# A change to a kernel

A Trainium2 kernel in raw Bass. Each change is traced through the code before it is run; then its result is given, and at the end why.

## The inputs

From the reference program:

~~~python
kernel_name = 'mk_cond_resid_d2_seqx_r4_6ac99e'
_drawn_inputs = setup_inputs
def setup_inputs(seed: int=0):
    np.random.seed(seed)
    _w = jnp.asarray
    def _rec_inputs():
        import jax
        import jax.numpy as jnp
        _rk = jax.random.key(seed)
        x = -0.000125 + 0.9999 * jax.random.normal(jax.random.fold_in(_rk, 1), (16, 256, 256), jnp.float32)
        _lenS = 256 - jax.random.randint(jax.random.fold_in(_rk, 7), (16,), 0, max(1, 256 // 4) + 1, jnp.int32)
        _lenS2 = 256 - jax.random.randint(jax.random.fold_in(_rk, 8), (16,), 0, max(1, 256 // 4) + 1, jnp.int32)
        cond_1024 = jax.random.uniform(jax.random.fold_in(_rk, 11), (16, 256), jnp.float32, 0.0, 0.999927)
        return (x, cond_1024)
    x, cond_1024 = _rec_inputs()
    def _L0_cond_setup():
        import jax, jax.numpy as jnp
        import numpy as np
        DT = 0.001
        key = jax.random.key(seed)
        k1, k2 = jax.random.split(key)
        inputs = jax.random.normal(k1, (16, 512, 256), dtype=jnp.float32)
        initial_state = jax.random.uniform(k2, (16, 256), dtype=jnp.float32)
        return {'inputs': inputs, 'initial_state': initial_state}
    _L0_cond_all = _L0_cond_setup()
    _L0_cond_in = {k: v for k, v in _L0_cond_all.items() if k in ()}
    del _L0_cond_all
    def _L1_cond_setup():
        import jax, jax.numpy as jnp
        import numpy as np
        D, HS, HE, E, K = (256, 512, 256, 8, 2)
        B, T = (4, 256)
        N_SHARED = 1
        key = jax.random.key(seed)
        ks = jax.random.split(key, 9)
        g = lambda k, shape, s: jax.random.normal(k, shape, jnp.float32) * s
        return {'x': g(ks[0], (B, T, D), 1.0), 't_emb': g(ks[1], (B, D), 1.0), 'router_W': g(ks[2], (2 * D, E), 0.01), 'router_bias': jnp.zeros((E,), jnp.float32), 'w1': g(ks[3], (D, HS), 0.02), 'w3': g(ks[4], (D, HS), 0.02), 'w2': g(ks[5], (HS, D), 0.02), 'W1e': g(ks[6], (E, D, HE), 0.02), 'W2e': g(ks[7], (E, HE, D), 0.02)}
    _L1_cond_all = _L1_cond_setup()
    _L1_cond_in = {k: v for k, v in _L1_cond_all.items() if k in ('router_W', 'router_bias', 'w1', 'w3', 'w2', 'W1e', 'W2e')}
    del _L1_cond_all
    return {'x': x, 'cond_1024': cond_1024, 'L1_cond_router_W': _L1_cond_in['router_W'], 'L1_cond_router_bias': _L1_cond_in['router_bias'], 'L1_cond_w1': _L1_cond_in['w1'], 'L1_cond_w3': _L1_cond_in['w3'], 'L1_cond_w2': _L1_cond_in['w2'], 'L1_cond_W1e': _L1_cond_in['W1e'], 'L1_cond_W2e': _L1_cond_in['W2e']}
def setup_inputs(seed=0):
    import zlib
    import numpy as np
    out = dict(_drawn_inputs(seed))
    spreads = {'L1_cond_router_bias': (0.0, 0.646)}
    factors = {'L1_cond_router_W': 5.024, 'L1_cond_W1e': 4.891, 'L1_cond_W2e': 4.037}
    for name, (base, spread) in spreads.items():
        noise = np.random.default_rng([zlib.crc32(name.encode()), seed]).standard_normal(out[name].shape)
        drawn = base * np.exp(spread * noise) if base else spread * noise
        out[name] = jnp.asarray(drawn.astype(out[name].dtype))
    for name, factor in factors.items():
        out[name] = (out[name] * factor).astype(out[name].dtype)
    return out
~~~

## The kernel

This version passes the check below. Parts that the changes do not touch are left out, as marked.

~~~python
import concourse.bass as bass
from concourse import mybir
from contextlib import ExitStack
P = 128
T = 256
GT = 512
HALVES = 2
CHUNK = 1024
def expert_tiles(tokens, experts):
    tiles = 2 * tokens // P + experts - 1
    return tiles + tiles % 2
def build_spiking_moe(nc, x_t, cond_t, router_w, router_b, w_all, out, x1_cols, x1_rows, y_rows):
    F32 = mybir.dt.float32
    F32R = mybir.dt.float32r
    I32 = mybir.dt.int32
# ... lines 16 to 19 left out
    CC, _, N = x_t.shape
    C = CC * P
    NB = cond_t.shape[2]
    E = router_b.shape[0]
    NG = N // GT
    HG = NG // HALVES
    BG = GT // T
    TT = GT // P
    NT = N // P
    HT = NT // HALVES
    SB = 4
    UP_S, DN_S, EXP = 0, 2 * CHUNK, 3 * CHUNK
    SHARED_CHUNKS = EXP // CHUNK
    NCHUNK = SHARED_CHUNKS + E
    TILES = expert_tiles(N // HALVES, E)
    STEPS = TILES // 2
    XR = 4
    PEEL = XR
    PAD = 6
    LOOPS = (STEPS - PEEL) // XR
    assert PEEL + LOOPS * XR == STEPS and LOOPS == HG and STEPS % 2 == 0
    UNITS = NT // 2
    DT = 0.001
# ... lines 43 to 48 stand in the diff
        def sb(name, shape, dt=F32):
            return ctx.enter_context(nc.sbuf_tensor(name, shape, dt))
        def sem(name):
            return ctx.enter_context(nc.semaphore(name))
        w_hi = sb("w_hi", [P, NCHUNK * CHUNK], F32R)
        w_lo = sb("w_lo", [P, NCHUNK * CHUNK], F32R)
        base = sb("base", [P, NT, C])
# ... lines 56 to 64 left out
        ident = sb("ident", [P, P])
# ... lines 66 to 72 stand in the diff
        front = sb("front", [P, 4, BG * (T + 1) + 2])
        W1 = BG * (T + 1)
        rates = front[:, 0, 0:BG * T].rearrange("p (b t) -> p b t", b=BG)
# ... lines 76 to 78 left out
        pot = front[:, 2, 0:W1].rearrange("p (b t) -> p b t", b=BG)
        spikes = front[:, 2, 0:BG * T].rearrange("p (b t) -> p b t", b=BG)
        pot_int = front[:, 3, 0:W1].rearrange("p (b t) -> p b t", b=BG).bitcast(I32)
        yv = [front[:, 2 * n:2 * n + 2, :].rearrange("p a b -> p (a b)")[:, 0:4 * C].rearrange(
# ... lines 83 to 89 stand in the diff
        hot_s = sb("hot_s", [P, 2, HT, E])
# ... lines 91 to 99 left out
        hot = sb("hot", [P, 2, HT, E])
        member = sb("member", [P, E, HT])
        prefix = sb("prefix", [P, E, HT])
        prefix_x = sb("prefix_x", [P, E, HT])
        n127 = sb("n127", [P, E], I32)
        n_tiles_i = sb("n_tiles_i", [P, E], I32)
        n_tiles = sb("n_tiles", [P, E])
# ... lines 107 to 123 stand in the diff
        exp_i = [sb(f"exp_i{h}", [1, TILES + 2 * PAD], I32) for h in range(HALVES)]
        g_col = sb("g_col", [P, 2 * XR], I32)
# ... lines 126 to 138 left out
        ps = [ctx.enter_context(nc.psum_tensor(f"ps{n}", [P, GT], F32)) for n in range(4)]
        ps_d = [ctx.enter_context(nc.psum_tensor(f"ps_d{n}", [P, GT], F32)) for n in range(2)]
        ps_r = ctx.enter_context(nc.psum_tensor("ps_r", [P, GT], F32))
        ps_t = ctx.enter_context(nc.psum_tensor("ps_t", [P, GT], F32))
        s_w = [sem(f"w_loaded{n}") for n in range(NCHUNK)]
        s_small = sem("small_loaded")
        s_const = sem("const_made")
# ... lines 146 to 151 left out
        s_x = [sem(f"x_loaded{c}") for c in range(CC)]
        s_front = sem("front_step")
# ... lines 154 to 158 left out
        s_xst = sem("x1_cols_stored")
        s_xre = sem("x1_cols_reloaded")
        s_xhi = sem("x_hi_made")
# ... lines 162 to 167 stand in the diff
        s_up = sem("up_done")
# ... lines 169 to 172 left out
        s_down = sem("down_done")
        s_base = sem("base_made")
        s_xg = [sem(f"rows_gathered{n}") for n in range(XR)]
        s_gcol = sem("gather_columns_copied")
# ... lines 177 to 189 left out
        s_cmid = sem("first_choice_added")
# ... lines 191 to 198 stand in the diff
        def hold(engine, name):
# ... lines 200 to 205 stand in the diff
            for s in range(PEEL):
# ... lines 207 to 216 left out
        def _(sp):
            def load_x(g, c):
                after(sp, s_front, (g - 1) * FRONT_STEPS + (c + 1) * FRONT_STEPS // CC if not (isinstance(g, int) and g == 0) else 0)
                hold(sp, "sp")
                sp.dma_start(x_in[:, c, :, :].rearrange("p b t -> p (b t)"),
                             x_t[c, :, bass.ds(g * GT, GT)]).then_inc(s_x[c], 16)
                sp.dma_start(init[:, c, :], cond_t[:, c, bass.ds(g * BG, BG)]).then_inc(s_x[c], 16)
            def store_cols(g):
                sp.wait_ge(s_front, (g + 1) * FRONT_STEPS)
                hold(sp, "sp")
                sp.dma_start(x1_cols[bass.ds(g - HG, 1), :, :].rearrange("a p n -> p (a n)"),
                             x1[:, :, :].rearrange("p c n -> p (c n)")).then_inc(s_xst, 16)
            def store_rows(g, h):
                sp.wait_ge(s_xev, 2 * (g + 1))
                hold(sp, "sp")
# ... lines 232 to 238 stand in the diff
                             x1_cols[bass.ds(g - HG, 1), :, :].rearrange("a p n -> p (a n)")).then_inc(s_xre, 16)
            def store_y(h, s, k):
                sp.wait_ge(s_ey, STEPS * h + s + 1)
                hold(sp, "sp")
                sp.dma_start(y_rows[h][bass.ds(s * 2 * P, 2 * P), :].rearrange("(u p) c -> p u c", p=P),
# ... lines 244 to 260 stand in the diff
                hold(sp, "sp")
                sp.dma_start(out[bass.ds(u * 2 * P, 2 * P), :].rearrange("(t p) c -> p t c", p=P),
                             base[:, bass.ds(u * 2, 2), :]).then_inc(s_out, 16)
            load_x(0, 0)
            sp.dma_start(rw[:, :, :], router_w).then_inc(s_small, 16)
# ... lines 266 to 272 stand in the diff
            load_x(1, 1)
            for g in range(HG):
                store_rows(g, 0)
                if g + 2 <= HG:
# ... lines 277 to 284 stand in the diff
            sp.wait_ge(s_out, 16 * UNITS)
        @block.gpsimd
        def _(pool):
            def load_w(k):
# ... lines 289 to 296 stand in the diff
            nc.gpsimd.memset(same_e[:, :, :], 1.0).then_inc(s_const, 1)
            for h in range(HALVES):
# ... lines 299 to 305 stand in the diff
                                    base=0, pattern=[[-1, P]], channel_multiplier=1).then_inc(s_const, 1)
            nc.gpsimd.affine_select(out=earlier[:, :], in_=earlier[:, :], compare_op=ALU.is_gt, fill=0.0,
                                    base=0, pattern=[[1, P]], channel_multiplier=-1).then_inc(s_const, 1)
            nc.gpsimd.memset(same_e[:, :, 0:1], 0.0).then_inc(s_const, 1)
            for k in range(NCHUNK):
# ... lines 311 to 315 left out
                else:
                    raw = w_raw_e[:, k % 2, :]
                    nc.gpsimd.tensor_copy(w_hi[:, cols], raw).then_inc(s_pw, 1)
                    pool.wait_ge(s_pw, k - SHARED_CHUNKS + 1)
# ... lines 320 to 325 stand in the diff
                        after(pool, s_xg[r], 2 * 16 * (STEPS // XR * h + turns(k, i, XR)))
                    hold(pool, "pool")
# ... lines 328 to 331 left out
                for u in range(2):
                    c = 2 * (k % XR) + u
# ... lines 334 to 341 stand in the diff
                                      ).then_inc(s_ccol, 1)
                pool.wait_ge(s_ccol, u + 1)
                hold(pool, "pool")
                for q in range(4):
# ... lines 346 to 381 stand in the diff
                if half == 0:
                    act_e.wait_ge(s_front, (g + 1) * FRONT_STEPS)
                else:
                    act_e.wait_ge(s_xre, 16 * (g - HG + 1))
                after(act_e, s_up, g * SB)
                after(act_e, s_xlo, g)
                nc.scalar.activation(x_hi[:, :, :], (x1 if half == 0 else x_re)[:, :, :], ACT.Copy).then_inc(s_xhi, 1)
            def copy_rows(g, r):
                act_e.wait_ge(s_xt, 2 * g + r + 1)
# ... lines 391 to 397 stand in the diff
                    nc.scalar.activation(act[:, b % 2, :], ps[2 * (b % 2)][:, :], ACT.Silu).then_inc(s_act, 1)
                    if g == 0 and b < 2:
                        copy_rows(0, b)
# ... lines 401 to 418 stand in the diff
                        nc.scalar.activation(xt_hi[k % 2].rearrange("p c s -> p (c s)"), ps[0][:, :],
                                             ACT.Copy).then_inc(s_exhi, 1)
# ... lines 421 to 424 left out
                    if 2 <= k <= STEPS + 1:
                        act_e.wait_ge(s_eht, S - 1)
                        after(act_e, s_edn, S - 3)
                        nc.scalar.activation(ht_hi[k % 2].rearrange("p c s -> p (c s)"), ps[2][:, :],
                                             ACT.Copy).then_inc(s_ehhi, 1)
                    if 3 <= k:
# ... lines 431 to 445 stand in the diff
            for g in range(HG - 1):
                shared(g, g + 1)
            shared(HG - 1, None, 0)
            act_e.wait_ge(s_down, HG * SB)
            act_e.wait_ge(s_hlo, HG * SB)
            act_e.wait_ge(s_wlo, SHARED_CHUNKS)
# ... lines 452 to 458 stand in the diff
            act_e.wait_ge(s_hlo, (HG + 2) * SB)
# ... lines 460 to 465 left out
        def _(dve):
            def front_steps(g, xst=None):
                n = FRONT_STEPS // CC
                def done(ins):
                    ins.then_inc(s_front, 1)
# ... lines 471 to 508 stand in the diff
                            if xst is None:
                                after(dve, s_xhi, g)
                                after(dve, s_xlo, g)
                            else:
                                dve.wait_ge(s_xst, 16 * xst)
# ... lines 514 to 521 stand in the diff
            def place_steps(h):
                n = [0]
                base_n = h * PLACE_STEPS
                def done(ins):
                    n[0] += 1
                    ins.then_inc(s_place, 1)
                def need_last():
                    dve.wait_ge(s_place, base_n + n[0])
# ... lines 530 to 541 left out
                def top_two():
# ... lines 543 to 556 left out
                    for k in range(2):
                        done(nc.vector.tensor_tensor(hot[:, k, :, :],
                                                     count[:, 0:E].unsqueeze(1).to_broadcast([P, HT, E]),
                                                     top_f[:, k, :].unsqueeze(2).to_broadcast([P, HT, E]),
                                                     ALU.is_equal))
                    need_last()
# ... lines 563 to 577 stand in the diff
                    need_last()
# ... lines 579 to 587 left out
                    done(nc.vector.tensor_tensor(gate_m[:, :, :], chosen[:, :, :],
                                                 recip_g[:, :].unsqueeze(1).to_broadcast([P, 2, HT]), ALU.mult))
# ... lines 590 to 595 stand in the diff
                    need_last()
# ... lines 597 to 622 left out
                    need_last()
# ... lines 624 to 650 stand in the diff
                            dve.wait_ge(s_base, 2 * (u // 2 + 1))
                        dve.wait_ge(s_yv[par], 4 * 16 * seen)
                    else:
                        dve.wait_ge(s_cmid, u + 1)
                    for t in range(2):
                        tile = base[:, bass.ds(2 * u + t, 1), :].rearrange("p a c -> p (a c)")
                        last = nc.vector.scalar_tensor_tensor(
                            tile, yv[par][:, 2 * t + k, :],
                            gate[:, k, bass.ds(2 * u + t, 1)],
                            tile, ALU.mult, ALU.add)
# ... lines 661 to 667 stand in the diff
                                        x_hi[:, :, :].bitcast(F32), ALU.subtract).then_inc(s_xlo, 1)
# ... lines 669 to 696 left out
            def spread(steps, shares):
                lists, at = [], 0
                for n in shares:
                    lists.append(steps[at:at + n])
                    at += n
                assert at >= len(steps)
                return lists
# ... lines 704 to 709 stand in the diff
# ... lines 710 to 712 left out
                    if 2 <= k <= STEPS + 1:
                        dve.wait_ge(s_ehhi, S - 1)
                        after(dve, s_edn, S - 3)
# ... lines 716 to 728 stand in the diff
# ... lines 729 to 735 left out
            for c in range(CC):
                nc.vector.tensor_tensor(cond_rw[:, c, :, :], cond[:, c, :].unsqueeze(2).to_broadcast([P, NB, E]),
                                        rw[:, CC + c, :].unsqueeze(1).to_broadcast([P, NB, E]),
                                        ALU.mult).then_inc(s_crw, 1)
            for f in fronts[FRONT_STEPS:lead]:
# ... lines 741 to 757 stand in the diff
                dve.wait_ge(s_yst[n], 2 * 16 * STEPS // 2)
# ... lines 759 to 764 left out
        def _(pe):
# ... lines 766 to 789 left out
            def logits(g, n):
                pe.wait_ge(s_front, (g + 1) * FRONT_STEPS)
                for t in range(TT):
                    for c in range(CC):
                        last = nc.tensor.matmul(ps_r[:, bass.ds(n * TT * E + t * E, E)], x1[:, c, t * P:(t + 1) * P],
                                                rw[:, c, :], start=(c == 0), stop=(c == CC - 1))
                last.then_inc(s_logit, 1)
            def to_rows(g, r):
                after(pe, s_xev, 2 * g + r)
                for t in range(2):
                    for c in range(CC):
                        n = (2 * r + t) * P
                        last = nc.tensor.transpose(ps_t[:, t * C + c * P:t * C + (c + 1) * P], x1[:, c, n:n + P],
                                                   ident[:, :])
                last.then_inc(s_xt, 1)
            def ranks(h):
                pe.wait_ge(s_place, h * PLACE_STEPS + PREFIX_STEP)
                dst = ps_r[:, HT * E:2 * HT * E]
                nc.tensor.matmul(dst, earlier[:, :], member[:, :, :].rearrange("p e t -> p (e t)"), start=True, stop=False)
                nc.tensor.matmul(dst, ones[:, 0:P], prefix_x[:, :, :].rearrange("p e t -> p (e t)"), start=False, stop=True)
                nc.tensor.matmul(ps_r[:, 2 * HT * E:2 * HT * E + E], ones[:, 0:P], prefix[:, :, HT - 1],
# ... lines 811 to 821 stand in the diff
                pe.wait_ge(s_crw, CC)
                for c in range(CC):
                    last = nc.tensor.matmul(ps_r[:, PS_COND:PS_COND + NB * E], ones[:, 0:P],
                                            cond_rw[:, c, :, :].rearrange("p b e -> p (b e)"),
                                            start=(c == 0), stop=(c == CC - 1))
                last.then_inc(s_cl, 1)
                pe.wait_ge(s_clc, 1)
            def shared(g, ahead=None, h=None):
                pe.wait_ge(s_xlo, g + 1)
# ... lines 831 to 836 stand in the diff
                    to_rows(0, 0)
                up(g, 1)
                if g == 0:
# ... lines 840 to 860 stand in the diff
                    pe.wait_ge(s_xg[k % XR], 2 * 16 * (STEPS // XR * h + turns(k, i, XR) + 1))
                    after(pe, s_exlo, S)
                    for u in range(2):
                        for c in range(CC):
                            last = nc.tensor.transpose(ps[0][:, c * 2 * P + u * P:c * 2 * P + (u + 1) * P],
# ... lines 866 to 881 left out
                def step(s, k, i):
# ... lines 883 to 890 stand in the diff
                        products(ps[1], xt_hi[(k - 1) % 2], xt_lo[(k - 1) % 2], 2 + k % 2, 0).then_inc(s_eup, 1)
                    if 2 <= k <= STEPS + 1:
# ... lines 893 to 899 left out
                        last.then_inc(s_eht, 1)
                    if 3 <= k:
# ... lines 902 to 912 stand in the diff
            for g in range(HG - 1):
                shared(g, g + 1)
            shared(HG - 1, None, 0)
# ... lines 916 to 923 stand in the diff
            shared(HG + 2)
            shared(HG + 3)
def kernel(**inputs):
# ... lines 927 to 932 left out
    CC = C // P
    N = B * seq
    w1, w3, w2 = f["L1_cond_w1"], f["L1_cond_w3"], f["L1_cond_w2"]
    w1e, w2e = f["L1_cond_W1e"], f["L1_cond_W2e"]
    E = w1e.shape[0]
# ... lines 938 to 961 left out
    slots = expert_tiles(N // HALVES, E) * P
# ... lines 963 to 966 left out
~~~

## The check

Each version is built for the chip and then run in the instruction-level simulator with its race detector on. The run must end, and the outputs must be finite and agree with the reference within bounds. A version can fail by a data race, a semaphore race, a deadlock, NaN or inf, wrong values, a read of memory that it has not written, or a refusal by the build. The simulator fills memory that was never written with NaN and refuses most reads of bytes that still belong to an earlier tile.

## Change 1, to the kernel above

~~~diff
--- before.py
+++ after.py
@@ -43,6 +43,8 @@
     PER_SPIKE = 999.99993896484375
     THIRD = 1.0 / 3.0
     PS_COND = 2 * HT * E
+    HOTS = 8
+    BATCHES = 2 * HT // HOTS
     INST = 2 * HT
     ctx = ExitStack()
     with ctx:
@@ -66,7 +68,7 @@
         earlier = sb("earlier", [P, P])
         count = sb("count", [P, P])
         same_e = sb("same_e", [P, E, HT])
-        ids = sb("ids", [P, 2, HT])
+        tok = sb("tok", [P, 2, HT])
         x_in = sb("x_in", [P, CC, BG, T])
         init = sb("init", [P, CC, BG])
         x1 = sb("x1", [P, CC, GT])
@@ -83,7 +85,7 @@
             "p (q c) -> p q c", q=4) for n in range(2)]
         logit = sb("logit", [P, HT, E])
         score = sb("score", [P, HT, E])
-        sel = sb("sel", [P, HT, E])
+        sel = logit
         top = sb("top", [P, HT, 8])
         top_i = sb("top_i", [P, HT, 8], U32)
         top_f = sb("top_f", [P, 2, HT])
@@ -107,17 +109,15 @@
         end_tile = sb("end_tile", [P, E])
         first_tile = sb("first_tile", [P, E])
         first_slot = sb("first_slot", [P, E])
-        slot_e = sb("slot_e", [P, E, HT])
+        slot_e = prefix_x
         slot_f = sb("slot_f", [P, INST])
         slot_i = [sb(f"slot_i{h}", [P, INST], I32) for h in range(HALVES)]
         lane_i = sb("lane_i", [P, INST], I32)
         tile_i = sb("tile_i", [P, INST], I32)
         lane_f = sb("lane_f", [P, INST])
         tile_f = sb("tile_f", [P, INST])
-        LR = 8
-        lane_hot = sb("lane_hot", [P, LR, P])
-        tile_hot = sb("tile_hot", [P, LR, TILES])
-        tok_2 = sb("tok_2", [P, TILES], I32)
+        lane_hot = sb("lane_hot", [P, 2, HOTS, P], F32R)
+        tile_hot = sb("tile_hot", [P, INST, TILES], F32R)
         tok_i = sb("tok_i", [P, TILES], I32)
         past_e = sb("past_e", [1, TILES, E])
         exp_f = sb("exp_f", [1, TILES])
@@ -162,6 +162,8 @@
         s_xlo = sem("x_lo_made")
         s_place = sem("place_step")
         s_ranks = sem("ranks_summed")
+        s_rate = sem("rates_made")
+        s_int = sem("potentials_rounded")
         s_hot = sem("lane_one_hots_made")
         s_thot = sem("tile_one_hots_made")
         s_used = sem("one_hots_used")
@@ -191,8 +193,8 @@
         s_comb = sem("unit_summed")
         s_out = sem("out_stored")
         s_held = {e: sem(f"held_{e}") for e in ("sp", "act", "dve", "pool", "pe")}
-        FRONT_STEPS = 22
-        LOGIT_STEP, PREFIX_STEP, SLOT_STEP, PLACE_STEPS = 1, 10 + 2 * HT, 34 + 2 * HT, 39 + 2 * HT
+        FRONT_STEPS = 18
+        LOGIT_STEP, PREFIX_STEP, TILE_STEP, TOKEN_STEP, PLACE_STEPS = 1, 8 + 2 * HT, 25 + 2 * HT, 29 + 2 * HT, 40 + 2 * HT
         def after(engine, semaphore, value):
             if not (isinstance(value, int) and value <= 0):
                 engine.wait_ge(semaphore, value)
@@ -200,6 +202,16 @@
             engine.sem_inc(s_held[name], 1)
         def rows_stored(engine, h, g):
             engine.wait_ge(s_xrow[HG if h == 1 else g], 16 * HG if h == 1 else 16)
+        def front_beside(k, i):
+            if i is None:
+                return HG if k < PEEL else None
+            return None if isinstance(i, int) and i == LOOPS - 1 else HG + 1 + i
+        def slot_of(u, turn=False):
+            return 0 if turn or HG <= u < 2 * HG else u % 2
+        def gathered(u, turn=False):
+            if turn or HG <= u < 2 * HG:
+                return u - HG // 2 + 1
+            return u // 2 + 1 + (0 if u < HG else HG // 2 if u % 2 == 0 else -HG // 2)
         def turns(k, i, d):
             return k // d + (0 if i is None else i * (XR // d))
         def expert_phase(loop, step):
@@ -232,7 +244,7 @@
                 sp.dma_start(x1_rows[h][bass.ds((g - h * HG) * GT, GT), :].rearrange("(t p) c -> p t c", p=P),
                              base[:, bass.ds(g * TT, TT), :]).then_inc(s_xrow[HG if h == 1 else g], 16)
             def reload(g):
-                sp.wait_ge(s_xst, 16 * (g - HG + 2))
+                sp.wait_ge(s_xst, 16 * (g - HG + 1))
                 after(sp, s_xlo, g)
                 hold(sp, "sp")
                 sp.dma_start(x_re[:, :, :].rearrange("p c n -> p (c n)"),
@@ -244,17 +256,20 @@
                              y_sb[:, k % 2, :].rearrange("p (u c) -> p u c", u=2)).then_inc(s_yst[k % 2], 16)
             def experts(h):
                 def step(s, k, i):
+                    if h == 0 and i is not None and k == PEEL and front_beside(k, i) is not None:
+                        load_x(HG + 1 + i, 0)
+                    if h == 0 and i is not None and k == PEEL + 1:
+                        store_cols(HG + i)
+                        if front_beside(k, i) is not None:
+                            load_x(HG + 1 + i, 1)
+                        else:
+                            reload(HG)
                     if 3 <= k < STEPS + 3:
                         store_y(h, s - 3, k - 3)
-                    if i is not None and k == PEEL + XR - 1 and h == 0:
-                        if not (isinstance(i, int) and i == LOOPS - 1):
-                            for c in range(CC):
-                                load_x(HG + i + 1, c)
-                        store_cols(HG + i)
+                    if h == 0 and i is not None and k == PEEL + 3:
                         store_rows(HG + i, 1)
-                    if i is not None and k == PEEL + XR - 1 and h == 1:
-                        for p in range(2):
-                            store_out(2 * i + p)
+                    if h == 1 and i is not None and k == PEEL + XR - 1:
+                        store_out(HG + i)
                 expert_phase(nc.sync.Fori, step)
             def store_out(u):
                 sp.wait_ge(s_comb, u + 3)
@@ -266,7 +281,6 @@
             sp.dma_start(cond[:, :, :], cond_t).then_inc(s_small, 16)
             sp.dma_start(rb[:, :], router_b.partition_broadcast(P)).then_inc(s_small, 16)
             load_x(0, 1)
-            sp.sem_inc(s_xst, 16)
             for k in range(SHARED_CHUNKS):
                 sp.dma_start(w_raw_s[:, k, :], w_all[:, k * CHUNK:(k + 1) * CHUNK]).then_inc(s_w[k], 16)
             load_x(1, 0)
@@ -277,8 +291,13 @@
                     load_x(g + 2, 0)
                     load_x(g + 2, 1)
             experts(0)
-            for g in range(HG, NG):
-                reload(g)
+            reload(HG + 1)
+            store_out(0)
+            store_out(1)
+            reload(HG + 2)
+            store_out(2)
+            store_out(3)
+            reload(HG + 3)
             experts(1)
             for u in range(UNITS // 2, UNITS):
                 store_out(u)
@@ -289,8 +308,6 @@
                 if k >= SHARED_CHUNKS + 2:
                     pool.wait_ge(s_wlo, k - 1)
                 nc.gpsimd.dma_start(w_raw_e[:, k % 2, :], w_all[:, k * CHUNK:(k + 1) * CHUNK]).then_inc(s_w[k], 16)
-            load_w(SHARED_CHUNKS)
-            load_w(SHARED_CHUNKS + 1)
             nc.gpsimd.memset(ones[:, :], 1.0).then_inc(s_const, 1)
             nc.gpsimd.memset(ident[:, :], 0.0).then_inc(s_const, 1)
             nc.gpsimd.memset(earlier[:, :], 1.0).then_inc(s_const, 1)
@@ -299,7 +316,7 @@
                 nc.gpsimd.memset(exp_i[h][:, :], 0).then_inc(s_const, 1)
             nc.gpsimd.iota(count[:, :], pattern=[[1, P]], base=0, channel_multiplier=0,
                            allow_small_or_imprecise_dtypes=True).then_inc(s_const, 1)
-            nc.gpsimd.iota(ids[:, :, :], pattern=[[1, 2], [2 * P, HT]], base=1, channel_multiplier=2,
+            nc.gpsimd.iota(tok[:, :, :], pattern=[[0, 2], [P, HT]], base=0, channel_multiplier=1,
                            allow_small_or_imprecise_dtypes=True).then_inc(s_const, 1)
             pool.wait_ge(s_const, 8)
             nc.gpsimd.affine_select(out=ident[:, :], in_=ident[:, :], compare_op=ALU.not_equal, fill=1.0,
@@ -320,6 +337,9 @@
                 nc.gpsimd.tensor_tensor(w_lo[:, cols], raw, w_hi[:, cols].bitcast(F32), ALU.subtract).then_inc(s_wlo, 1)
                 if SHARED_CHUNKS <= k < NCHUNK - 2:
                     load_w(k + 2)
+                if k == 0:
+                    load_w(SHARED_CHUNKS)
+                    load_w(SHARED_CHUNKS + 1)
             def gather(h, s, k, i):
                 if k % XR == 0:
                     for r in range(XR):
@@ -334,8 +354,9 @@
                     nc.gpsimd.indirect_dma_start(
                         xg[:, k % XR, u, :], None, x1_rows[h],
                         bass.IndirectOffsetOnAxis(ap=g_col[:, c:c + 1], axis=0)).then_inc(s_xg[k % XR], 16)
-            def gather_y(h, u, par):
-                pool.wait_ge(s_comb, u + 1)
+            def gather_y(h, u, turn=False):
+                par = slot_of(u, turn)
+                pool.wait_ge(s_comb, u + 2 if turn or HG <= u <= 2 * HG else u + 1)
                 hold(pool, "pool")
                 nc.gpsimd.tensor_copy(c_col[:, par, :].rearrange("p (t k) -> p k t", k=2),
                                       slot_i[h][:, :].rearrange("p (k t) -> p k t", k=2)[:, :, bass.ds(2 * u - h * HT, 2)]
@@ -346,36 +367,29 @@
                     nc.gpsimd.indirect_dma_start(
                         yv[par][:, q, :], None, y_rows[h],
                         bass.IndirectOffsetOnAxis(ap=c_col[:, par, q:q + 1], axis=0)).then_inc(s_yv[par], 16)
-            def tile_hots(h):
-                pool.wait_ge(s_place, h * PLACE_STEPS + SLOT_STEP)
-                for j in range(INST):
-                    after(pool, s_used, h * INST + j - LR + 1)
-                    nc.gpsimd.tensor_scalar(tile_hot[:, j % LR, :], count[:, 0:TILES], tile_f[:, j:j + 1],
-                                            ids[:, :, :].rearrange("p k t -> p (k t)")[:, j:j + 1],
-                                            ALU.is_equal, ALU.mult).then_inc(s_thot, 1)
             def y_rows_stored(h):
                 for n in range(2):
                     pool.wait_ge(s_yst[n], 16 * (h + 1) * STEPS // 2)
             def experts(h):
-                pool.wait_ge(s_place, (h + 1) * PLACE_STEPS)
+                pool.wait_ge(s_place, h * PLACE_STEPS + TOKEN_STEP)
                 for g in range(HG):
                     rows_stored(pool, h, g)
                 def step(s, k, i):
-                    if h == 1 and i is not None and k % 2 == 1:
-                        gather_y(0, 2 * i + k // 2 % 2, k // 2 % 2)
+                    if h == 1 and i is not None and k == PEEL + 1:
+                        gather_y(0, HG + i, True)
                     if k < STEPS:
                         gather(h, s, k, i)
                 expert_phase(nc.gpsimd.Fori, step)
             pool.wait_ge(s_wlo, NCHUNK)
-            tile_hots(0)
             experts(0)
-            tile_hots(1)
             y_rows_stored(0)
             pool.wait_ge(s_front, NG * FRONT_STEPS)
+            for u in range(HG):
+                gather_y(0, u)
             experts(1)
             y_rows_stored(1)
             for u in range(UNITS // 2, UNITS):
-                gather_y(1, u, u % 2)
+                gather_y(1, u)
         @block.scalar
         def _(act_e):
             def split(g, half):
@@ -391,7 +405,17 @@
                 hold(act_e, "act")
                 nc.scalar.activation(base[:, bass.ds(g * TT + 2 * r, 2), :].rearrange("p t c -> p (t c)"),
                                      ps_t[:, :], ACT.Copy).then_inc(s_xev, 1)
+            n_front = FRONT_STEPS // CC
+            def rates_of(g, c):
+                act_e.wait_ge(s_x[c], 32 * (g + 1))
+                after(act_e, s_front, g * FRONT_STEPS + c * n_front - 1)
+                nc.scalar.activation(rates, x_in[:, c, :, :], ACT.Relu, scale=DT).then_inc(s_rate, 1)
+            def rounded(g, c):
+                act_e.wait_ge(s_front, g * FRONT_STEPS + c * n_front + 5)
+                nc.scalar.activation(pot_int, pot, ACT.Copy).then_inc(s_int, 1)
             def shared(g, ahead, h=None):
+                if g + 1 < HG:
+                    rounded(g + 1, 1)
                 for b in range(SB):
                     act_e.wait_ge(s_up, g * SB + b + 1)
                     after(act_e, s_hid, g * SB + b - 1)
@@ -401,18 +425,25 @@
                     if h is not None and b == 0:
                         act_e.wait_ge(s_place, h * PLACE_STEPS + LOGIT_STEP)
                         nc.scalar.activation(score[:, :, :], logit[:, :, :], ACT.Sigmoid).then_inc(s_score, 1)
+                    if g + 2 < HG and b == 1:
+                        rates_of(g + 2, 0)
+                    if g + 2 < HG and b == 2:
+                        rounded(g + 2, 0)
                     act_e.wait_ge(s_hid, g * SB + b + 1)
                     after(act_e, s_down, g * SB + b + 1 - SB)
                     nc.scalar.activation(hid_hi[:, b, :], hid[:, b % 2, :], ACT.Copy).then_inc(s_hhi, 1)
                 if ahead is not None:
                     split(ahead, ahead // HG)
+                    if g + 2 < HG:
+                        rates_of(g + 2, 1)
                     if ahead < HG:
                         copy_rows(ahead, 0)
                         copy_rows(ahead, 1)
             def experts(h):
                 def step(s, k, i):
                     S = STEPS * h + s
-                    K = STEPS * h + k
+                    if h == 0 and k == STEPS + 1:
+                        split(HG, 1)
                     if k < STEPS:
                         act_e.wait_ge(s_ext, S + 1)
                         after(act_e, s_eup, S - 1)
@@ -431,15 +462,30 @@
                         act_e.wait_ge(s_edn, S - 2)
                         after(act_e, s_yst[(k - 3) % 2], 16 * (STEPS // 2 * h + turns(k - 3, i, 2)))
                         nc.scalar.activation(y_sb[:, (k - 3) % 2, :], ps[3][:, :], ACT.Copy).then_inc(s_ey, 1)
-                    if h == 0 and i is not None and k == PEEL + XR - 1:
-                        copy_rows(HG + i, 0)
-                        copy_rows(HG + i, 1)
+                    if h == 0 and i is not None and PEEL + 1 <= k <= PEEL + 2:
+                        copy_rows(HG + i, k - PEEL - 1)
+                    if h == 0 and front_beside(k, i) is not None:
+                        g, c = front_beside(k, i), k // 2 % 2
+                        if k % 2 == 0:
+                            rates_of(g, c)
+                        else:
+                            rounded(g, c)
                 expert_phase(nc.scalar.Fori, step)
-            for k in range(SHARED_CHUNKS):
+            def split_w(k):
                 act_e.wait_ge(s_w[k], 16)
                 nc.scalar.activation(w_hi[:, k * CHUNK:(k + 1) * CHUNK], w_raw_s[:, k, :],
                                      ACT.Copy).then_inc(s_whi, 1)
+            rates_of(0, 0)
+            rounded(0, 0)
+            rates_of(0, 1)
+            split_w(0)
+            split_w(1)
+            rounded(0, 1)
+            split_w(2)
             split(0, 0)
+            rates_of(1, 0)
+            rounded(1, 0)
+            rates_of(1, 1)
             act_e.wait_ge(s_cl, 1)
             nc.scalar.activation(cond_logit[:, :, :].rearrange("p b e -> p (b e)"), ps_r[:, PS_COND:PS_COND + NB * E],
                                  ACT.Copy).then_inc(s_clc, 1)
@@ -452,7 +498,6 @@
             experts(0)
             act_e.wait_ge(s_eht, STEPS)
             act_e.wait_ge(s_edn, STEPS)
-            split(HG, 1)
             shared(HG, HG + 1, 1)
             shared(HG + 1, HG + 2)
             act_e.wait_ge(s_down, (HG + 2) * SB)
@@ -471,38 +516,28 @@
                 def chunk(c):
                     def need(k):
                         dve.wait_ge(s_front, g * FRONT_STEPS + c * n + k)
-                    def rate():
-                        dve.wait_ge(s_x[c], g * 32 + 32)
-                        if c == 1:
-                            need(0)
-                        else:
-                            after(dve, s_front, g * FRONT_STEPS)
-                        done(nc.vector.tensor_scalar(rates, x_in[:, c, :, :], 0.0, DT, ALU.max, ALU.mult))
                     def start_col():
+                        after(dve, s_front, g * FRONT_STEPS + c * n)
                         done(nc.vector.tensor_scalar(pot[:, :, 0], init[:, c, :], 0.0, None, ALU.add))
                     def scan(b):
-                        need(1)
+                        dve.wait_ge(s_rate, CC * g + c + 1)
                         done(nc.vector.tensor_tensor_scan(sums[:, b, :], ones[:, :], rates[:, b, :], 0.0,
                                                           ALU.mult, ALU.add))
                     def add_init(b):
-                        need(3 + b)
+                        need(2 + b)
                         done(nc.vector.tensor_scalar(pot[:, b, 1:T + 1], sums[:, b, :], init[:, c, b:b + 1],
                                                      None, ALU.add))
-                    def to_int():
-                        need(6)
-                        hold(dve, "dve")
-                        done(nc.vector.tensor_copy(pot_int, pot))
                     def rounded_up():
-                        need(7)
+                        dve.wait_ge(s_int, CC * g + c + 1)
                         done(nc.vector.tensor_tensor(above, pot_int, pot, ALU.is_gt))
                     def floor():
-                        need(8)
+                        need(6)
                         done(nc.vector.tensor_tensor(floors, pot_int, above, ALU.subtract))
                     def spike():
-                        need(9)
+                        need(7)
                         done(nc.vector.tensor_tensor(spikes, floors[:, :, 1:T + 1], floors[:, :, 0:T], ALU.subtract))
                     def new_x1():
-                        need(10)
+                        need(8)
                         if c == 0:
                             after(dve, s_logit, g)
                             after(dve, s_xt, 2 * g)
@@ -514,8 +549,8 @@
                         done(nc.vector.scalar_tensor_tensor(
                             x1[:, c, :].rearrange("p (b t) -> p b t", b=BG), spikes,
                             PER_SPIKE, x_in[:, c, :, :], ALU.mult, ALU.add))
-                    return [rate, start_col, lambda: scan(0), lambda: scan(1), lambda: add_init(0),
-                            lambda: add_init(1), to_int, rounded_up, floor, spike, new_x1]
+                    return [start_col, lambda: scan(0), lambda: scan(1), lambda: add_init(0),
+                            lambda: add_init(1), rounded_up, floor, spike, new_x1]
                 steps = chunk(0) + chunk(1)
                 assert len(steps) == FRONT_STEPS
                 return steps
@@ -563,15 +598,16 @@
                 def prefixes():
                     done(nc.vector.tensor_tensor(member[:, :, :], hot[:, 0, :, :].rearrange("p t e -> p e t"),
                                                  hot[:, 1, :, :].rearrange("p t e -> p e t"), ALU.add))
-                    for k in range(2):
-                        done(nc.vector.tensor_tensor(hot_s[:, k, :, :], hot[:, k, :, :], score[:, :, :], ALU.mult))
-                    dve.wait_ge(s_place, base_n + n[0] - 2)
+                    need_last()
                     done(nc.vector.tensor_tensor_scan(flat(prefix), flat(same_e), flat(member), 0.0,
                                                       ALU.mult, ALU.add))
                     need_last()
                     done(nc.vector.tensor_tensor(prefix_x[:, :, :], prefix[:, :, :], member[:, :, :], ALU.subtract))
                     assert n[0] == PREFIX_STEP, n[0]
                 def gates():
+                    for k in range(2):
+                        done(nc.vector.tensor_tensor(hot_s[:, k, :, :], hot[:, k, :, :], score[:, :, :], ALU.mult))
+                    need_last()
                     done(nc.vector.tensor_reduce(chosen[:, :, :], hot_s[:, :, :, :], axis=AX.X, op=ALU.add))
                     need_last()
                     done(nc.vector.tensor_tensor(denom[:, :], chosen[:, 0, :], chosen[:, 1, :], ALU.add))
@@ -590,6 +626,7 @@
                     need_last()
                     done(nc.vector.tensor_tensor(gate[:, :, h * HT:(h + 1) * HT], gate_m[:, :, :],
                                                  half[:, :].unsqueeze(1).to_broadcast([P, 2, HT]), ALU.add))
+                    assert n[0] == PLACE_STEPS, n[0]
                 def slots():
                     dve.wait_ge(s_ranks, h + 1)
                     done(nc.vector.tensor_scalar(n127[:, :], ps_r[:, 2 * HT * E:2 * HT * E + E], P - 1.0, None, ALU.add))
@@ -624,27 +661,36 @@
                     done(nc.vector.tensor_copy(lane_f[:, :], lane_i[:, :]))
                     done(nc.vector.tensor_copy(tile_f[:, :], tile_i[:, :]))
                     need_last()
-                    assert n[0] == SLOT_STEP, n[0]
-                def one_hots(j):
-                    after(dve, s_used, h * INST + j - LR + 1)
-                    nc.vector.tensor_scalar(lane_hot[:, j % LR, :], count[:, :], lane_f[:, j:j + 1], None,
+                def tile_hots():
+                    rows = tile_hot[:, :, :]
+                    done(nc.vector.tensor_tensor(rows, count[:, 0:TILES].unsqueeze(1).to_broadcast([P, INST, TILES]),
+                                                 tile_f[:, :].unsqueeze(2).to_broadcast([P, INST, TILES]), ALU.is_equal))
+                    need_last()
+                    done(nc.vector.tensor_tensor(rows, rows.bitcast(F32),
+                                                 tok[:, :, :].rearrange("p k t -> p (k t)").unsqueeze(2).to_broadcast([P, INST, TILES]),
+                                                 ALU.mult))
+                    assert n[0] == TILE_STEP, n[0]
+                def lane_hots(b):
+                    after(dve, s_used, h * BATCHES + b - 1)
+                    nc.vector.tensor_tensor(lane_hot[:, b % 2, :, :], count[:, :].unsqueeze(1).to_broadcast([P, HOTS, P]),
+                                            lane_f[:, b * HOTS:(b + 1) * HOTS].unsqueeze(2).to_broadcast([P, HOTS, P]),
                                             ALU.is_equal).then_inc(s_hot, 1)
                 def tokens():
+                    dve.wait_ge(s_used, (h + 1) * BATCHES)
+                    after(dve, s_gcol, h * STEPS // XR)
+                    done(nc.vector.tensor_copy(tok_i[:, :], ps_t[:, 0:TILES]))
                     done(nc.vector.tensor_tensor(past_e[:, :, :], count[0:1, 0:TILES].unsqueeze(2).to_broadcast([1, TILES, E]),
                                                  end_tile[0:1, :].unsqueeze(1).to_broadcast([1, TILES, E]), ALU.is_ge))
                     need_last()
                     done(nc.vector.tensor_reduce(exp_f[:, :], past_e[:, :, :], axis=AX.X, op=ALU.add))
                     need_last()
-                    done(nc.vector.tensor_scalar(exp_i[h][:, PAD:PAD + TILES], exp_f[:, :], E - 1.0, float(CHUNK), ALU.min, ALU.mult))
-                    dve.wait_ge(s_used, (h + 1) * INST)
-                    after(dve, s_gcol, h * STEPS // XR)
-                    done(nc.vector.tensor_scalar(tok_2[:, :], ps_t[:, 0:TILES], -1.0, 0.0, ALU.add, ALU.max))
-                    need_last()
-                    done(nc.vector.tensor_scalar(tok_i[:, :], tok_2[:, :], 1, None, ALU.logical_shift_right))
-                    assert n[0] == PLACE_STEPS, n[0]
-                hots = [lambda j=j: one_hots(j) for j in range(INST)]
-                return [[choose, top_two], [prefixes, gates], [slots], hots[0:INST // 2], hots[INST // 2:] + [tokens]]
-            def unit_steps(u, par, seen):
+                    done(nc.vector.tensor_scalar(exp_i[h][:, PAD:PAD + TILES], exp_f[:, :], E - 1.0, float(CHUNK),
+                                                 ALU.min, ALU.mult))
+                    assert n[0] == TOKEN_STEP, n[0]
+                lanes = [lambda b=b: lane_hots(b) for b in range(BATCHES)]
+                return [choose, top_two, prefixes, slots, tile_hots, *lanes, tokens, gates]
+            def unit_steps(u, turn=False):
+                par, seen = slot_of(u, turn), gathered(u, turn)
                 def add(k):
                     if k == 0:
                         if isinstance(u, int):
@@ -661,7 +707,7 @@
                     last.then_inc(s_cmid if k == 0 else s_comb, 1)
                 return [lambda: add(0), lambda: add(1)]
             def units(a, b):
-                return [f for u in range(a, b) for f in unit_steps(u, u % 2, u // 2 + 1)]
+                return [f for u in range(a, b) for f in unit_steps(u)]
             def split(g, half):
                 dve.wait_ge(s_xhi, g + 1)
                 nc.vector.tensor_tensor(x_lo[:, :, :], (x1 if half == 0 else x_re)[:, :, :],
@@ -704,6 +750,8 @@
             def experts(h):
                 def step(s, k, i):
                     S = STEPS * h + s
+                    if h == 0 and k == STEPS + 1:
+                        split(HG, 1)
                     if k < STEPS:
                         dve.wait_ge(s_exhi, S + 1)
                         after(dve, s_eup, S - 1)
@@ -716,13 +764,15 @@
                         nc.vector.tensor_tensor(ht_lo[k % 2].rearrange("p c s -> p (c s)"), ps[2][:, :],
                                                 ht_hi[k % 2].rearrange("p c s -> p (c s)").bitcast(F32),
                                                 ALU.subtract).then_inc(s_ehlo, 1)
-                    if i is not None and h == 0:
-                        steps = front_steps(HG + i, i + 1)
-                        n = k - PEEL
-                        for f in steps[n * 6:n * 6 + 6]:
+                    n = (0, 5, 9, 14, FRONT_STEPS)
+                    if h == 0 and i is not None and k == PEEL:
+                        for f in front_steps(HG + i, 1)[n[3]:]:
                             f()
-                    if i is not None and h == 1 and k % 2 == 1:
-                        for f in unit_steps(2 * i + k // 2 % 2, k // 2 % 2, i + 1):
+                    if h == 0 and k % XR and front_beside(k, i) is not None:
+                        for f in front_steps(front_beside(k, i), None if i is None else i + 1)[n[k % XR - 1]:n[k % XR]]:
+                            f()
+                    if h == 1 and i is not None and k == PEEL + XR - 1:
+                        for f in unit_steps(HG + i, True):
                             f()
                 expert_phase(nc.vector.Fori, step)
             dve.sem_inc(s_comb, 2)
@@ -741,17 +791,17 @@
                 f()
             for g in range(HG - 1):
                 todo = fronts[lead + g * FRONT_STEPS:lead + (g + 1) * FRONT_STEPS]
-                shared(g, spread(todo, (3, 4, 4, 4, 7)), g + 1, 0, g - 1 if g > 0 else None)
+                shared(g, spread(todo, (6, 4, 5, 3, 0)), g + 1, 0, g - 1 if g > 0 else None)
             dve.wait_ge(s_clc, 1)
-            shared(HG - 1, place_steps(0), None, 0, HG - 2)
+            place = place_steps(0)
+            shared(HG - 1, [place[0:1], place[1:2], place[2:3], place[3:7], place[7:]], None, 0, HG - 2)
             finish(HG - 1)
-            dve.wait_ge(s_down, HG * SB)
             experts(0)
             for n in range(2):
                 dve.wait_ge(s_yst[n], 16 * STEPS // 2)
-            split(HG, 1)
-            shared(HG, place_steps(1), HG + 1, 1)
-            shared(HG + 1, [[]] * (SB + 1), HG + 2, 1, HG)
+            place = place_steps(1)
+            shared(HG, [place[0:1], place[1:2], place[2:3], units(0, 1), units(1, 2)], HG + 1, 1)
+            shared(HG + 1, [units(2, 3), place[3:4], place[4:7], place[7:9], place[9:] + units(3, 4)], HG + 2, 1, HG)
             finish(HG + 1)
             experts(1)
             for n in range(2):
@@ -811,11 +861,12 @@
                                  start=True, stop=True).then_inc(s_ranks, 1)
             def slot_tokens(h, a, b):
                 pe.wait_ge(s_xev, 2 * HG * (h + 1))
-                for j in range(a, b):
-                    pe.wait_ge(s_hot, h * INST + j + 1)
-                    pe.wait_ge(s_thot, h * INST + j + 1)
-                    last = nc.tensor.matmul(ps_t[:, 0:TILES], lane_hot[:, j % LR, :], tile_hot[:, j % LR, :],
-                                            start=(j == 0), stop=(j == INST - 1))
+                pe.wait_ge(s_place, h * PLACE_STEPS + TILE_STEP)
+                for n in range(a, b):
+                    pe.wait_ge(s_hot, h * BATCHES + n + 1)
+                    for j in range(n * HOTS, (n + 1) * HOTS):
+                        last = nc.tensor.matmul(ps_t[:, 0:TILES], lane_hot[:, n % 2, j % HOTS, :], tile_hot[:, j, :],
+                                                start=(j == 0), stop=(j == INST - 1))
                     last.then_inc(s_used, 1)
             def cond_products():
                 pe.wait_ge(s_small, 16 * 3)
@@ -831,6 +882,8 @@
                 if g == 0:
                     pe.wait_ge(s_wlo, SHARED_CHUNKS)
                 up(g, 0)
+                if h == 1:
+                    ranks(1)
                 if g == 0:
                     cond_products()
                     logits(0, 0)
@@ -840,21 +893,23 @@
                     to_rows(0, 1)
                 up(g, 2)
                 down(g, 0)
-                if h is not None:
-                    ranks(h)
                 up(g, 3)
+                if h == 0:
+                    ranks(0)
                 down(g, 1)
+                if h == 1:
+                    slot_tokens(1, 0, BATCHES // 2)
                 down(g, 2)
                 if ahead is not None:
                     logits(ahead, ahead)
                     to_rows(ahead, 0)
                 if h is not None:
-                    slot_tokens(h, 0, INST // 2)
+                    slot_tokens(h, *((0, BATCHES // 2) if h == 0 else (BATCHES // 2, BATCHES)))
                 down(g, 3)
                 if ahead is not None:
                     to_rows(ahead, 1)
-                if h is not None:
-                    slot_tokens(h, INST // 2, INST)
+                if h == 0:
+                    slot_tokens(0, BATCHES // 2, BATCHES)
             def experts(h):
                 weights_of = []
                 def to_channels(S, s, k, i):
@@ -883,8 +938,12 @@
                     S = STEPS * h + s
                     if k % 2 == 0:
                         load_experts(s)
+                    if h == 0 and i is not None and k == PEEL + 1:
+                        logits(HG + i, i)
                     if k < STEPS:
                         to_channels(S, s, k, i)
+                    if h == 0 and i is not None and k == PEEL + 2:
+                        to_rows(HG + i, 1)
                     if 1 <= k <= STEPS:
                         pe.wait_ge(s_exlo, S)
                         after(pe, s_ege, S - 1)
@@ -902,11 +961,9 @@
                         pe.wait_ge(s_ehlo, S - 2)
                         after(pe, s_ey, S - 3)
                         products(ps[3], ht_hi[(k - 3) % 2], ht_lo[(k - 3) % 2], k % 2, CC * C).then_inc(s_edn, 1)
-                    if h == 0 and i is not None and k == PEEL + XR - 1:
-                        logits(HG + i, i)
+                    if h == 0 and i is not None and k == PEEL + 1:
                         to_rows(HG + i, 0)
-                        to_rows(HG + i, 1)
-                pe.wait_ge(s_place, (h + 1) * PLACE_STEPS)
+                pe.wait_ge(s_place, h * PLACE_STEPS + TOKEN_STEP)
                 pe.wait_ge(s_wlo, NCHUNK)
                 expert_phase(nc.tensor.Fori, step)
             pe.wait_ge(s_const, 11)
@@ -916,8 +973,8 @@
             pe.wait_ge(s_hid, HG * SB)
             experts(0)
             pe.wait_ge(s_ey, STEPS)
-            shared(HG, None, 1)
-            shared(HG + 1)
+            shared(HG)
+            shared(HG + 1, None, 1)
             pe.wait_ge(s_hid, (HG + 2) * SB)
             experts(1)
             pe.wait_ge(s_ey, 2 * STEPS)
~~~

### Trace

1. The diff, hunk by hunk.
- Constants: HOTS=8 and BATCHES=4 are added.
- Buffers: `ids` becomes `tok`. `sel` aliases `logit`, and `slot_e` aliases `prefix_x`. `lane_hot` and `tile_hot` become larger F32R buffers, and `tok_2` goes.
- Semaphores: `s_rate` and `s_int` are new. FRONT_STEPS goes 22→18, and the place step numbers change.
- Helpers: `front_beside`, `slot_of`, `gathered`.
- SP: loads, column stores and reloads move. The initial `sem_inc(s_xst, 16)` goes, and output stores are spread out.
- Pool: `load_w` moves, a new iota appears, tile one-hots leave, and `gather_y` is rescheduled.
- ACT: takes over `rates` and `pot_int` through `rates_of` and `rounded`, placed in the prologue, `shared` and `experts`. `split(HG, 1)` moves.
- DVE: front chunks shrink to 9 steps. Place steps are regrouped, one-hots are batched, and units are rescheduled.
- PE: `ranks`, `slot_tokens`, `logits` and `to_rows` move.

2. Sizes. N=4096, NG=8, HG=4, CC=2, BG=2, HT=16, INST=32, TILES=40, STEPS=20, LOOPS=4. `lane_hot` grows by 4096 bytes and `tile_hot` by 3840. `sel`, `slot_e` and `tok_2` give back 512+512+160. Net growth is 6752 bytes per partition. The total cannot be formed from the printed lines.

3. Do the place counts agree? The old numbers were prefix 42, slot 66, place 71. Removing two `hot_s` products gives prefix 40. TILE_STEP=57 leaves 15 slot steps plus two tile products. Tokens add four, giving 61. Old gates were 24-15=9, plus two `hot_s` makes 11, giving 72 = PLACE_STEPS. They agree.

4. Are the aliases safe? `slot_e` is written in `slots`, after `dve.wait_ge(s_ranks, h + 1)`. That increment sits on a PE matmul issued after the one reading `prefix_x`, and matmuls complete in order. The exact lines using `sel` are left out; the printed ACT read of `logit` ends in `s_score`.

5. Is a token number exact through F32R? `tok` runs from 0 to 2047, which is 11 significant bits, and each output receives at most one nonzero product. Empty slots give token 0, the old result of the clamp. No fault shows here.

6. Front counts, one chunk: start 1, scans 2 and 3, adds 4 and 5, then rounded_up 6, floor 7, spike 8, new_x1 9. `rounded` waits for base+5, when both adds are finished. `rounded_up` waits for `s_int`, then `need(6)`, `need(7)` and `need(8)` follow correctly. For `rates_of`, g*18+c*9-1 means the preceding chunk's spike is finished. The local arithmetic holds.

7. ACT order in the prologue: rates(0,0), rounded(0,0), rates(0,1), rounded(0,1), split(0,0), rates(1,0), rounded(1,0), rates(1,1), the `s_clc` copy, then `shared(0, 1)`. rates(1,1) waits for 18+9-1=26, which is group 1 chunk 0 up to its spike. The value of `lead` is left out, so where DVE leaves the prologue is not shown, but the step order is `chunk(0) + chunk(1)` whatever it is.

8. ACT entering `shared(0)`. The new first statement is `if g + 1 < HG: rounded(g + 1, 1)`, hence rounded(1,1). Its wait is `s_front, g * FRONT_STEPS + c * n_front + 5` = 18+9+5 = 32. What must happen for DVE to reach 32? Step number 27 is `new_x1` of group 1, chunk 0, and steps 28 to 32 follow it on the same in-order engine.

9. What does step 27 wait for? In `new_x1`, c==0, g=1: `after(dve, s_logit, g)` is 1, and `after(dve, s_xt, 2 * g)` is 2. x1 has a single copy, so both transposes of group 0 have to finish first.

10. Who makes `s_xt` reach 2? PE `to_rows(0, 0)` gives the first. `to_rows(0, 1)` begins with `after(pe, s_xev, 2 * g + r)`, here `s_xev >= 1`, because `ps_t` must be evacuated. Only its last transpose gives the second increment.

11. Who increments `s_xev`? `copy_rows(g, r)` on ACT: `ACT.Copy).then_inc(s_xev, 1)`. For group 0 it is called at `if g == 0 and b < 2: copy_rows(0, b)`, inside the `b` loop of `shared(0)`. That loop comes after rounded(1,1) in ACT's stream. The prologue from `rates_of(0, 0)` to `shared` is printed as hunk lines plus context and contains no `copy_rows`.

12. The ring is closed. ACT waits at rounded(1,1) for `s_front` 32. DVE waits at step 27 for `s_xt` 2, holding `s_front` at 26. PE can run `to_rows(0, 0)`, giving `s_xt` 1, then waits for `s_xev` 1. ACT issues `copy_rows(0, 0)` only after its blocked wait. Could another increment break it? `s_front` is raised only by the front's `done`, and no printed line seeds `s_xev` or `s_xt`. The `lead` value or DVE's interleaving in `shared` cannot help, since neither moves step 27 after step 32.

13. Why did the former code escape? `to_int` was a DVE operation, so ACT carried no wait on group 1 chunk 1 before `copy_rows(0, 0)`. ACT reached Silu b=0 and the copy freely. The added ACT wait is what closes the ring.

14. Remaining places. Unit slots: u=0,2 use slot 0 (counts 1,2), u=4..7 give 3..6, and u=8 gives 4+1+2=7. Slot 1 gets 1,2, then u=9 gives 5-2=3. `gather_y` waits for `s_comb` u+2 in turn mode, meaning unit u-1 finished. Both agree.

15. Front beside experts: group 4 runs at k=1,2,3 and its steps 14 onward at k=4 of trip 0. Trip i starts group 5+i at k=5..7. ACT rates and roundings fall at k=4..7 with c=0,0,1,1. The x1 wait is 16*(i+1), matching `store_cols(HG + i)` now that the seed of 16 is gone. This part holds.

16. Forecast. The ring in steps 8 to 12 is met in the first shared group, before any expert work and before the rescheduled gathers. It does not depend on timing. The other changed places inspected show no earlier fault; the prologue before it has only ordered waits. The run is expected to stop with ACT, DVE and PE waiting on each other.

Verdict before the run: it deadlocks (chance of passing: 4 in 100).

### Result

The version failed with a data race.

~~~text
RaceCondition: Single-core race (core 0)
READ(init) without proper synchronization with prior op WRITE(init) that updates x_loaded0 to 32, but this READ only waited on x_loaded0 >= 0. The prior op is SDMA packets on HWDGE queue of SP (qSPDynamicHW) engines 0,1,2,3,4,5,6,7,8,9,10,11,12,13,14,15 (#1 on engine 0).
Prior Instruction I-54 :  SP DMACopy out=[dt.float32@init_set:[[4, 128], [1, 2]]] in=[dt.float32@cond_t_set:[[32, 128], [1, 2]]] queue=qSPDynamicHW mode=Copy oob_is_err=True cce_op=AluOpType.bypass single_packet=False ant_dge_precooked=True  update:S[x_loaded0]+=16
Current Instruction I-1787 : DVE TensorScalarPtr wait:S[const_made]>=11 out=[dt.float32@front_set+1032:[[2064, 128], [257, 2]]] in=[dt.float32@init_set:[[4, 128], [1, 2]], 0] op0=AluOpType.add reverse0=False op1=AluOpType.bypass reverse1=False apply_transpose=False is_tensor_scalar_addr=False is_scalar_tensor_tensor=False is_tensor_tensor_scan=False negate_second_output=False  update:S[front_step]++1
~~~

## Trying a fix

The DVE `start_col` reads `init` having waited for `x_loaded0 >= 0`, that is nothing; I-54, SP's load of `init`, raises that semaphore from 16 to 32. `rate()` used to run first on DVE with `s_x[c]` at `g * 32 + 32`. The change moved that wait to ACT's `rates_of`, whose `s_rate` only `scan` awaits, so `start_col` precedes it. It is the first reader in each chunk, so a wait there covers both chunks and all groups. A second fault lies behind it: deciding steps 8 to 12 hold. `rounded(1, 1)` needs `s_front` 32, step 27 needs `s_xt` 2, and that needs `copy_rows(0, 0)`, later on ACT. The rounding must follow that copy, yet precede `s_front`'s later users.

~~~diff
--- before.py
+++ after.py
@@ -415,6 +415,4 @@
                 nc.scalar.activation(pot_int, pot, ACT.Copy).then_inc(s_int, 1)
             def shared(g, ahead, h=None):
-                if g + 1 < HG:
-                    rounded(g + 1, 1)
                 for b in range(SB):
                     act_e.wait_ge(s_up, g * SB + b + 1)
@@ -423,4 +421,6 @@
                     if g == 0 and b < 2:
                         copy_rows(0, b)
+                    if g + 1 < HG and b == 0:
+                        rounded(g + 1, 1)
                     if h is not None and b == 0:
                         act_e.wait_ge(s_place, h * PLACE_STEPS + LOGIT_STEP)
@@ -518,4 +518,5 @@
                         dve.wait_ge(s_front, g * FRONT_STEPS + c * n + k)
                     def start_col():
+                        dve.wait_ge(s_x[c], g * 32 + 32)
                         after(dve, s_front, g * FRONT_STEPS + c * n)
                         done(nc.vector.tensor_scalar(pot[:, :, 0], init[:, c, :], 0.0, None, ALU.add))
~~~

`start_col` now waits for both loads of its chunk, and the copy of the first rows precedes the rounding, so PE can raise `s_xt` to 2. No count or space changes. The risk is the left-out DVE `shared`: its first list must run before DVE waits for the block-0 `s_hhi`. The score, made at the same ACT place from `choose`, suggests that it does. The SBUF growth already passed the build. A further hidden fault remains possible. Chance of passing: 77 in 100.

The patched version passed the check.

The race is gone and no fault shows behind it; the patched version was not run on a chip. The added load wait cures the race. The ring was never reported by a run, so its hunk is not proven alone. That hunk also puts `rounded(g + 1, 1)` behind block 0's Silu for groups 1 and 2, where steps 8 to 12 show no ring. Its place rested on a guess at DVE's left-out `shared`.

## Why change 1 failed

A reader on one engine is ordered after a load if its own queue waits for the load's full count, or for something that follows such a wait; the first `start_col` had neither. The Trainium skill's DMA page says that data has landed only at the full increment. Before the change `rate()` ran first and protected the later `start_col` and `add_init`. On a chip, column 0 of `pot` could take stale bytes.

The trace in hindsight. Step 6 went wrong. It listed "start 1" and checked only the `s_front` counts, then wrote "The local arithmetic holds". It never asked who writes `init` before `pot[:, :, 0], init[:, c, :]`. The removed `dve.wait_ge(s_x[c], g * 32 + 32)` and the new `after(...)`, empty at value 0, stood in the same hunk and showed the race before the run. In chunk 1 of group 0 and in chunk 0 of the later groups the `after` is issued, but the `s_front` count that it waits for does not follow a wait for this chunk's load either.

Step 16's "The other changed places inspected show no earlier fault" is therefore false: `start_col` of group 0 comes long before step 27. Its next clause, "the prologue before it has only ordered waits", is false for the same reason, and the verdict named the wrong failure. Step 7 also left the `split_w` calls out of the ACT order, which does no harm.

The ring of steps 8 to 12 follows from the printed waits, but no run reported it, since the race came first. The patched version does not have it: `copy_rows(0, 0)` now precedes `rounded(1, 1)` on ACT.

To carry over. When a step that carried an engine's wait for a load moves to another engine, list every remaining read of the loaded buffers on the old engine and find the wait that covers the load before each one, with the first trip's value worked out, since a helper like `after` issues nothing at 0. A wait on another semaphore helps if its count follows a wait for that load; a count of compute steps does not by itself show that.
